# A change to a kernel

A Trainium2 kernel in Tile. Each change is traced through the code before it is run; then its result is given, and at the end why.

## The inputs

The reference program's inputs, by name, type and shape:

~~~text
x: float32 [6250, 256]
src: int32 [100000]
dst: int32 [100000]
edge_weight: float32 [100000]
L0_gnn_W_src: float32 [256, 256]
L0_gnn_gamma: float32 [256]
L0_gnn_beta: float32 [256]
L0_ffn_W1: float32 [256, 1024]
L0_ffn_b1: float32 [1024]
L0_ffn_Wg: float32 [1024, 8]
L0_ffn_bg: float32 [8]
L0_ffn_Wd: float32 [8, 1024, 256]
L0_ffn_bd: float32 [8, 256]
L1_gnn_W: float32 [256, 256]
L1_gnn_b: float32 [256]
L1_gnn_W1: float32 [256, 256]
L1_gnn_b1: float32 [256]
L1_gnn_W2: float32 [256, 256]
L1_gnn_b2: float32 [256]
L1_ffn_Wg: float32 [256, 8]
L1_ffn_bg: float32 [8]
L1_ffn_bias: float32 [8]
L1_ffn_W1: float32 [8, 256, 512]
L1_ffn_b1: float32 [8, 512]
L1_ffn_W2: float32 [8, 512, 256]
L1_ffn_b2: float32 [8, 256]
~~~

## The kernel

This version passes the check below. Parts that the changes do not touch are left out, as marked.

~~~python
from contextlib import ExitStack
import concourse.bass as bass
import concourse.tile as tile
from concourse import mybir
from concourse.ap import dram_disjoint_views
from concourse.bass import ds
from concourse._compat import with_exitstack
F16 = mybir.dt.float16
F32 = mybir.dt.float32
I32 = mybir.dt.int32
AF = mybir.ActivationFunctionType
OP = mybir.AluOpType
AX = mybir.AxisListType
ENG = mybir.EngineType
PSUM = bass.MemoryType.PSUM
DRAM = bass.MemoryType.DRAM
P = 128
NV = 6250
NT = 49
NP = NT * P
D = 256
E = 100000
EC = 896
EP = EC * P
NC = 784
CAP = 18
BCAP = CAP * P
NCH = 17
# ... lines 29 to 31 left out
WS = 64.0
IWS = 1.0 / WS
HID = 1024
NH = HID // P
EX = 8
EB = 32 + EX
NS0 = 56
FH = 512
NF = FH // P
WN = [(0, 9), (9, 21), (21, 32), (32, 42), (42, 49)]
NBM = 12
LAG = [4, 4, 4, 2, 2]
# ... lines 44 to 49 stand in the diff
DG = [8 * g + 1 for g in range(6)]
BATCH = [(0, 1), (1, 4), (4, 13)]
QR = [(g, min(g + 4, NT)) for g in range(0, NT, 4)]
def rows_at(idx):
    return bass.IndirectOffsetOnAxis(ap=idx, axis=0)
# ... lines 55 to 57 left out
def kernel_body(ctx: ExitStack, tc: tile.TileContext, a: dict, out: bass.AP, dbg=None):
    nc = tc.nc
    dbg = dbg or {}
    cst = ctx.enter_context(tc.tile_pool(name="cst", bufs=1))
    big = ctx.enter_context(tc.tile_pool(name="big", bufs=1))
    dram = ctx.enter_context(tc.tile_pool(name="dram", bufs=1, space=DRAM))
    stg = {}
    ident16 = cst.tile([P, P], F16, name="ident16")
    ident32 = cst.tile([P, P], F32, name="ident32")
# ... lines 67 to 69 left out
    eps = cst.tile([P, 1], F32, name="eps")
    iota_f = cst.tile([P, P], F32, name="iota_f")
    iota_2 = cst.tile([P, WD * NT, 2], F16, name="iota_2")
    iota_f16 = cst.tile([P, P], F16, name="iota_f16")
    thr = cst.tile([P, NT], F32, name="thr")
    thr_p = cst.tile([P, 1], F32, name="thr_p")
    part_f = cst.tile([P, 1], F32, name="part_f")
    nc.gpsimd.iota(part_f, pattern=[[0, 1]], base=0, channel_multiplier=1,
                   allow_small_or_imprecise_dtypes=True)
    row_e = cst.tile([P, 1], F32, name="row_e")
    rev8 = cst.tile([P, EX], F32, name="rev8")
    with tc.tile_pool(name="cini", bufs=1) as ci:
# ... lines 82 to 84 left out
        nc.vector.tensor_scalar(ident32, jp, 0.0, None, op0=OP.is_equal)
# ... lines 86 to 92 left out
    nc.gpsimd.iota(iota_f, pattern=[[1, P]], base=0, channel_multiplier=0,
                   allow_small_or_imprecise_dtypes=True)
# ... lines 95 to 97 left out
    iota_rep = iota_2[:, None, :P, :].to_broadcast([P, CAP // 2, P, 2])
# ... lines 99 to 104 left out
    xst = ctx.enter_context(ExitStack())
    x_sb = xst.enter_context(tc.tile_pool(name="xp", bufs=1, side="right")).tile([P, NT, D], F32, name="x_sb")
    dinv = big.tile([P, NT], F32, name="dinv")
    bns = ctx.enter_context(ExitStack())
    bnp = bns.enter_context(tc.tile_pool(name="bnp", bufs=1, side="right"))
# ... lines 110 to 115 left out
    feat_d = dram.tile([NP, 2 * D], F16, name="feat_d")
    src_d = dram.tile([EP], I32, name="src_d")
    dst_d = dram.tile([EP], I32, name="dst_d")
    deg_d = dram.tile([4 * len(DG), WB * WD], F32, name="deg_d")
    beg_d = dram.tile([NT * WB, 2], F32, name="beg_d")
    W1X = D + 8
# ... lines 122 to 129 stand in the diff
    rec_d = dram.tile([NT * STR, 4], F16, name="rec_d")
    cell_d = dram.tile([2 * NU * 64, 2], F32, name="cell_d")
    def split_weight(pool, src, kch, n, name):
        hi = pool.tile([P, kch, n], F16, name=name + "h")
        lo = pool.tile([P, kch, n], F16, name=name + "l")
        split_into(hi, lo, src, kch, n)
        return hi, lo
    def split_into(hi, lo, src, kch, n, pool_engine=False):
        v = src.rearrange("(k p) n -> p k n", p=P)
        step = max(1, 1024 // n)
        for k0 in range(0, kch, step):
            k1 = min(kch, k0 + step)
            st = stg["wt"].tile([P, 1024], F32, name="wstage")
            s = st[:, :(k1 - k0) * n].rearrange("p (k n) -> p k n", n=n)
            nc.sync.dma_start(s, v[:, k0:k1, :])
            nc.scalar.activation(hi[:, k0:k1], s, AF.Copy, scale=WS)
            if pool_engine:
                nc.gpsimd.tensor_scalar_mul(s, s, WS)
                nc.gpsimd.tensor_sub(lo[:, k0:k1], s, hi[:, k0:k1])
            else:
                nc.vector.scalar_tensor_tensor(lo[:, k0:k1], s, WS, hi[:, k0:k1], op0=OP.mult, op1=OP.subtract)
    def load_x(dst, g0, g1):
        f1 = min(g1, NT - 1)
        if g1 == NT:
            nc.vector.memset(dst[96:, f1 - g0, :], 0.0)
            nc.sync.dma_start(dst[:NV - f1 * P, f1 - g0, :], a['x'][f1 * P:NV, :])
        if f1 > g0:
            nc.sync.dma_start(dst[:, :f1 - g0, :], a['x'][g0 * P:f1 * P, :].rearrange("(t p) f -> p t f", p=P))
    def layer_norm(pool, srcs, dsts, mul=None, act=False):
        n = len(srcs)
        st = pool.tile([P, 4, 6], F32, name="ln_st")
        mv = pool.tile([P, 4, 2], F32, name="ln_mv")
        rs = pool.tile([P, 4], F32, name="ln_rs")
        for t in range(n):
            nc.vector.bn_stats(st[:, t, :], srcs[t])
        for t in range(n):
            nc.vector.bn_aggr(mv[:, t, :], st[:, t, :])
        nc.scalar.activation(rs[:, :n], mv[:, :n, 1], AF.Sqrt, bias=eps)
        nc.vector.reciprocal(rs[:, :n], rs[:, :n])
        if mul is not None:
            nc.vector.tensor_mul(rs[:, :n], rs[:, :n], mul)
        if act:
            nc.vector.scalar_tensor_tensor(mv[:, :n, 0], mv[:, :n, 0], -1.0, rs[:, :n], op0=OP.mult, op1=OP.mult)
        for t in range(n):
            if act:
                nc.scalar.activation(dsts[t], srcs[t], AF.Identity, bias=mv[:, t, 0:1], scale=rs[:, t:t + 1])
            else:
                nc.vector.tensor_scalar(dsts[t], srcs[t], mv[:, t, 0:1], rs[:, t:t + 1], op0=OP.subtract, op1=OP.mult)
    def split16(hl, src):
        nc.scalar.activation(hl[:, 0], src, AF.Copy)
        return nc.vector.tensor_sub(hl[:, 1], src, hl[:, 0])
    def rows_T(psp, src, dst):
        pt = psp.tile([P, 2, 2, P], F16, name="pt")
        for k in range(2):
            for s in range(2):
                nc.tensor.transpose(pt[:, k, s, :], src[:, s, k * P:(k + 1) * P], ident16)
        nc.scalar.activation(dst, pt, AF.Copy)
    def mm3(ps, terms, first=True, last=True):
        n = len(terms)
        for i, (lh, ll, rh, rl) in enumerate(terms):
            nc.tensor.matmul(ps, lh, rh, start=(first and i == 0), stop=False)
            nc.tensor.matmul(ps, lh, rl, start=False, stop=False)
# ... lines 192 to 198 stand in the diff
                if before is not None:
                    before(sl)
                low = sl.tile([P, P], F32, name="low")
                nc.vector.tensor_scalar(low, iota_f, part_f, None, op0=OP.is_lt)
                num = sl.tile([P, 1], F32, name="num")
                nc.vector.memset(num, 0.0)
                with tc.For_i(0, NC, 1) as c:
                    gi = sl.tile([P, 1], I32, name="gi")
                    ti = sl.tile([P, 1], I32, name="ti_")
                    nc.sync.dma_start(gi, gat_d[0:NC * P].rearrange("(p c) -> p c", p=P)[:, ds(c, 1)])
                    nc.sync.dma_start(ti, tgt_d[0:NC * P].rearrange("(p c) -> p c", p=P)[:, ds(c, 1)])
                    tf = sl.tile([P, 1], F32, name="tf_")
                    nc.vector.tensor_copy(tf, ti)
                    wt_ = sl.tile([P, 1], F32, name="wt_")
                    weight(sl, c, num, ti, wt_)
                    nc.vector.tensor_scalar_add(num, num, 1.0)
                    m = sl.tile([P, w], F32, name="m_")
                    nc.vector.memset(m, 0.0)
# ... lines 217 to 224 stand in the diff
                    if w > o:
                        nc.vector.tensor_copy(m[:, o:o + 1], wt_)
                    pt = slp.tile([P, P], F32, name="pt_")
                    nc.tensor.transpose(pt, tf.to_broadcast([P, P]), ident32)
                    same = sl.tile([P, P], F32, name="same")
                    nc.vector.tensor_scalar(same, pt, tf, None, op0=OP.is_equal)
# ... lines 231 to 236 left out
                    nc.vector.scalar_tensor_tensor(df, part_f, float(NP), tf, op0=OP.add, op1=OP.subtract)
                    nc.vector.scalar_tensor_tensor(df, df, dup, tf, op0=OP.mult, op1=OP.add)
# ... lines 239 to 241 left out
                    nc.gpsimd.indirect_dma_start(out=av, out_offset=None, in_=acc_d[:, :], in_offset=rows_at(ti[:, :1]))
                    nc.vector.tensor_add(av, av, pm)
                    nc.gpsimd.indirect_dma_start(out=acc_d[:, :], out_offset=rows_at(di[:, :1]), in_=av, in_offset=None)
                if after is not None:
                    after(sl, slp)
    flag3 = cst.tile([1, 1], I32, name="flag3")
    flag4 = cst.tile([1, 1], I32, name="flag4")
    def sort_edges(stk):
        so = stk.enter_context(tc.tile_pool(name="so", bufs=1))
# ... lines 251 to 253 left out
        sop = stk.enter_context(tc.tile_pool(name="sop", bufs=1, space=PSUM))
        with tc.tile_pool(name="zr", bufs=1) as zp:
# ... lines 256 to 259 left out
        val = so.tile([P, 4, NC], F16, name="val")
        with tc.tile_pool(name="sld", bufs=1) as sl:
            last = E - (P - 1) * NC
# ... lines 263 to 294 left out
        def step(u):
# ... lines 296 to 323 left out
            pb = sop.tile([NT, 2, 256], F32, name="s_pb")
# ... lines 325 to 331 left out
            for h in range(2):
                nc.gpsimd.indirect_dma_start(out=rec_d[:, :], out_offset=rows_at(at[:, h:h + 1]), in_=row[:, h, :],
                                             in_offset=None)
# ... lines 335 to 356 left out
    s1 = lnst.enter_context(tc.tile_pool(name="s1", bufs=3, side="right"))
    wsp = lnst.enter_context(tc.tile_pool(name="wsp", bufs=1, side="right"))
    wt = lnst.enter_context(tc.tile_pool(name="wts", bufs=2, side="right"))
    s1p = lnst.enter_context(tc.tile_pool(name="s1p", bufs=2, space=PSUM, side="right"))
    edg = gp0.enter_context(tc.tile_pool(name="edg", bufs=1))
# ... lines 362 to 372 left out
    with tc.tile_pool(name="zt0", bufs=1) as zp:
# ... lines 374 to 376 left out
    def features():
        stg["wt"] = wt
        wsh, wsl = split_weight(wsp, a['L0_gnn_W_src'], 2, D, "wsrc")
        for g0, g1 in QR:
# ... lines 381 to 383 left out
            for t in range(g0, g1):
                hl = s1.tile([P, 2, D], F16, name="hl")
                split16(hl, x_sb[:, t, :])
                hT = s1.tile([P, 2, 2, P], F16, name="hT")
# ... lines 388 to 390 left out
                ft = feat_sb[:, t]
# ... lines 392 to 399 left out
    NG, NW = len(DG), 4 * WB
# ... lines 401 to 403 left out
    with tc.tile_pool(name="ep", bufs=1) as ep, tc.tile_pool(name="epp", bufs=1, space=PSUM) as epp, \
            tc.tile_pool(name="dp", bufs=1) as dp, tc.tile_pool(name="dpp", bufs=1, space=PSUM) as dpp:
# ... lines 406 to 418 left out
        for _ in range(1):
            next(feats)
        row = ep.tile([NT, P], I32, name="row")
        nc.gpsimd.indirect_dma_start(out=row, out_offset=None, in_=dst_d.rearrange("(c k) -> c k", k=P),
                                     in_offset=rows_at(ci[:, :1]))
# ... lines 424 to 427 left out
        nc.vector.scalar_tensor_tensor(start, cf, float(P), off, op0=OP.mult, op1=OP.add)
# ... lines 429 to 448 left out
        nc.vector.tensor_scalar(cwf, pcw, float(P), None, op0=OP.mult)
        for _ in range(2):
# ... lines 451 to 454 left out
        for g in range(NG):
            nc.gpsimd.indirect_dma_start(out=rwi[:, g, :], out_offset=None, in_=dst_d.rearrange("(c k) -> c k", k=P),
                                         in_offset=rows_at(cwi[:, g:g + 1]))
# ... lines 458 to 461 left out
        nc.vector.tensor_scalar(nxi, cwf, float(P), None, op0=OP.add)
# ... lines 463 to 469 left out
        for g in range(NG):
            for t, v, ix in ((wsr[:, g, :], src_d, cwi), (wds[:, g, :], dst_d, cwi), (nxd[:, g:g + 1], dst_d, nxi)):
                nc.gpsimd.indirect_dma_start(out=t, out_offset=None, in_=v.rearrange("(n o) -> n o", o=1),
                                             in_offset=rows_at(ix[:, g:g + 1]))
        wsrc = ep.tile([NT, CAP, P], I32, name="wsrc")
        wdst = ep.tile([NT, CAP, P], I32, name="wdst")
        for k in range(CAP):
            for w, s in ((wsrc, src_d), (wdst, dst_d)):
                nc.gpsimd.indirect_dma_start(out=w[:, k, :], out_offset=None, in_=s.rearrange("(n o) -> n o", o=1),
                                             in_offset=rows_at(wi[:, k:k + 1]))
        for _ in range(4):
            next(feats)
        nc.gpsimd.indirect_dma_start(out=row, out_offset=None, in_=dst_d.rearrange("(n o) -> n o", o=1),
                                     in_offset=rows_at(wi[:, CAP:CAP + 1]))
        over = ep.tile([NT, 1], F32, name="over")
# ... lines 485 to 512 left out
        for _ in range(2):
# ... lines 514 to 516 left out
        nc.vector.tensor_scalar(ovw, ovw, float(WD), None, op0=OP.is_lt)
        for g in range(NG):
            nc.tensor.matmul(pfw, ovw[:, g:g + 1], ones32[:NW, 0:1], start=(g == 0), stop=(g == NG - 1))
        flag1 = edg.tile([1, 1], I32, name="flag1")
        nc.vector.tensor_scalar(flag1, pfw, bad1, 1.0, op0=OP.add, op1=OP.min)
# ... lines 522 to 544 left out
        nc.vector.scalar_tensor_tensor(cf1, dd, float(NT), ti1, op0=OP.mult, op1=OP.add)
# ... lines 546 to 550 left out
        for t16, res in ((lo16, slo1), (cl16, col1)):
            pt = dpp.tile([P, NG, NW], F16, name="pt16")
# ... lines 553 to 555 left out
    for _ in feats:
# ... lines 557 to 559 left out
    def left_out(pool, c, e, tgt, wt_):
# ... lines 561 to 571 left out
        nc.gpsimd.indirect_dma_start(out=bg, out_offset=None, in_=beg_d[:, :], in_offset=rows_at(bi[:, :1]))
# ... lines 573 to 578 left out
    def clear_more(pool):
        z = pool.tile([P, 2 * W1X], F32, name="z_")
        nc.vector.memset(z, 0.0)
        mv = more1_d.rearrange("(p n) c -> p (n c)", p=P)
        for q in range(0, (NP + P) * W1X // P, 2 * W1X):
            nc.sync.dma_start(mv[:, q:q + 2 * W1X], z)
    def add_more(pool, psp):
# ... lines 586 to 614 left out
    with tc.tile_pool(name="s2", bufs=2) as s2, tc.tile_pool(name="rows", bufs=10) as rows_p, \
            tc.tile_pool(name="s2p", bufs=2, space=PSUM) as s2p, tc.tile_pool(name="s2q", bufs=1, space=PSUM) as s2q:
        s_st = s2q.tile([P, 2, D], F32, name="s_st")
        s_sum, s_sq = s_st[:, 0], s_st[:, 1]
        def gathered(i, ps, pd):
            oh = s2.tile([P, CAP // 2, P, 2], F16, name="oh")
            nc.vector.tensor_tensor(oh, iota_rep, pairs(dstr[:, i // 2, :], P), op=OP.is_equal)
            for k in range(CAP):
                rt = rows_p.tile([P, 2 * D], F16, name="rt")
                nc.gpsimd.indirect_dma_start(out=rt, out_offset=None, in_=feat_d[:, :],
                                             in_offset=rows_at(src_i[:, k, i // 2:i // 2 + 1]))
# ... lines 626 to 667 left out
        for i in range(0, NT, 2):
# ... lines 669 to 671 left out
            if adj is not None:
                psd = s2p.tile([P, 2, D], F32, name="ps")
                work.append((dense(adj, psd.rearrange("p s f -> p (s f)")), NT))
            if i + 1 < NT:
                adj = s2.tile([P, NT, P], F16, name="adj", bufs=2)
                work.append((adjacency(i + 1, adj), 13))
            for k in range(CAP):
                for g, n in work:
                    for _ in range(n * (k + 1) // CAP - n * k // CAP):
                        next(g)
                if k == 8:
                    sort_step(i)
            for g, n in work:
                assert next(g, 1) == 1
            if i:
                finish(i - 1, psd, deg1[:, i // 2 - 1:i // 2])
            finish(i, ps, pd)
            if i + 1 < NT:
# ... lines 690 to 696 stand in the diff
        nc.vector.tensor_scalar_mul(sums, sums, 1.0 / NV)
        nc.vector.tensor_mul(m2, bn_mu, bn_mu)
        nc.vector.tensor_sub(bn_vr, bn_vr, m2)
    nc.scalar.activation(bn_vr, bn_vr, AF.Sqrt, bias=eps)
    nc.vector.reciprocal(bn_vr, bn_vr)
# ... lines 702 to 704 left out
    def bt(t, nb):
        return t[:, :, None].to_broadcast([P, nb, EX])
    def b8(t, nb):
        return t[:, None, :].to_broadcast([P, nb, EX])
    def first_max(pool, lg, n, nb):
# ... lines 710 to 713 left out
        nc.vector.tensor_tensor(t, lg, bt(m, nb), op=OP.is_equal)
# ... lines 715 to 717 left out
        nc.vector.tensor_tensor(o, b8(rev8, nb), bt(s, nb), op=OP.is_equal)
        return m, o
    def place(pool, keep, psp, picks, nb, ns, bufs=1):
# ... lines 721 to 733 left out
        pp = psp.tile([P, 2, EX], F32, name="py")
        nc.tensor.matmul(pp[:, 0, :], upper, cn, start=True, stop=True)
        nc.tensor.matmul(pp[:, 1, :], ones32, cn, start=True, stop=True)
        ti = pool.tile([P, EX], I32, name="ti")
        nc.vector.tensor_scalar(ti, pp[:, 1, :], 127.0, None, op0=OP.add)
        nc.vector.tensor_scalar(ti, ti, 7, None, op0=OP.logical_shift_right)
        tf = pool.tile([P, EX], F32, name="tf")
# ... lines 741 to 749 left out
        for i, pk in enumerate(picks):
# ... lines 751 to 756 left out
            res.append(pi)
        le = pool.tile([P, ns, EX], F32, name="tmp8")
        nc.vector.tensor_tensor(le, inc[:, None, :].to_broadcast([P, ns, EX]),
                                iota_f[:, :ns, None].to_broadcast([P, ns, EX]), op=OP.is_le)
        ef = keep.tile([P, ns], F32, name="ef", bufs=bufs)
        nc.vector.tensor_reduce(ef, le, axis=AX.X, op=OP.add)
        nc.vector.tensor_scalar_min(ef, ef, float(EX - 1))
# ... lines 764 to 766 left out
    def slots_of(pool, keep, psp, pos):
        ni = NT // 2 + 1
        pi = pool.tile([P, NT], I32, name="so_i")
        pq = pool.tile([P, 2, 2 * ni], F16, name="so_q")
        nc.vector.memset(pq, -1.0)
        nc.vector.tensor_scalar(pi, pos, 127, None, op0=OP.bitwise_and)
        nc.vector.tensor_copy(pq[:, 0, :NT], pi)
        nc.vector.tensor_scalar(pi, pos, 7, None, op0=OP.logical_shift_right)
        nc.vector.tensor_copy(pq[:, 1, :NT], pi)
        def hot(z, n, name):
            o = pool.tile([P, ni, n, 2], F16, name=name)
            nc.vector.tensor_tensor(o, iota_2[:, None, :n, :].to_broadcast([P, ni, n, 2]),
                                    pq[:, z].rearrange("p (a b) -> p a b", b=2)[:, :, None, :].to_broadcast([P, ni, n, 2]),
                                    op=OP.is_equal)
            return o
# ... lines 782 to 798 stand in the diff
            b1 = min(b0 + step, a1)
            rw = pool.tile([P, step, 2 * D], F16, name=tag)
            nc.sync.dma_start(rw[:, :b1 - b0], hr_d[b0 * P:b1 * P, :].rearrange("(q p) f -> p q f", p=P))
            for t in range(b0, b1):
                for i, ps in enumerate(poss):
                    nc.gpsimd.indirect_dma_start(out=hv[t * len(poss) + i], out_offset=rows_at(ps[:, t:t + 1]),
                                                 in_=rw[:, t - b0, :], in_offset=None)
    def logits_of(pool, lgr, parts, nb):
        lg = pool.tile([P, nb, EX], F32, name="lg")
        nc.vector.tensor_add(lg, lgr[:, :nb, :EX], lgr[:, :nb, EX:])
        nc.vector.scalar_tensor_tensor(lg, lg, IWS, b8(parts[0], nb), op0=OP.mult, op1=OP.add)
# ... lines 810 to 812 left out
    def bias_rows(pool, tmp, src, n, name, tag):
        f = tmp.tile([EB, n], F32, name=tag)
        nc.vector.memset(f, 0.0)
        nc.sync.dma_start(f[:EX], src)
        nc.sync.dma_start(f[32:], src)
        b = pool.tile([EB, n], F16, name=name)
        nc.scalar.activation(b, f, AF.Copy, scale=WS)
        nc.vector.scalar_tensor_tensor(b[32:], f[32:], WS, b[32:], op0=OP.mult, op1=OP.subtract)
        return b
    def expert_rows(pool, ef, ns, bufs=1):
# ... lines 823 to 832 left out
    def spilled(pool, c, num, tgt, wt_):
# ... lines 834 to 844 left out
        nc.vector.tensor_scalar(ki, ki, 3, 6, op0=OP.logical_shift_right, op1=OP.logical_shift_left)
        nc.vector.tensor_add(bi, bi, ki)
        bg = pool.tile([P, 2], F32, name="sp_s")
        nc.gpsimd.indirect_dma_start(out=bg, out_offset=None, in_=cell_d[:, :], in_offset=rows_at(bi[:, :1]))
        nc.vector.scalar_tensor_tensor(f, f, -float(STR), bg[:, 0:1], op0=OP.mult, op1=OP.add)
        nc.vector.tensor_add(f, f, sv[:, 0:1])
        nc.vector.tensor_scalar(f, f, float(BCAP), None, op0=OP.is_ge)
        nc.vector.tensor_scalar(sv[:, 0:1], sv[:, 0:1], float(CELL), None, op0=OP.is_ge)
        nc.vector.tensor_max(f, f, sv[:, 0:1])
        nc.vector.tensor_mul(wt_, sv[:, 1:2], f)
    add_edges(flag3[0:1, 0:1], moredeg_d, 8, None, dst_d, src_d, spilled)
    g3 = ctx.enter_context(tc.tile_pool(name="g3c", bufs=1))
    dsti = g3.tile([P, NT, CAP], I32, name="dsti")
    slo = g3.tile([P, NT, CAP], F16, name="slo")
    whl = g3.tile([P, 2, NT, CAP], F16, name="whl")
    def records(rc):
        for j in range(0, NT, 7):
            v = slice(j, j + 7)
            recs = rc.tile([P, 7, CAP, 4], F16, name="recs", bufs=2)
            rv = rec_d.rearrange("(j s) c -> j s c", s=STR)[j:j + 7]
            nc.sync.dma_start(recs[:, :, :NCH].rearrange("p j k c -> p j (k c)"),
                              rv[:, :NCH * P, :].rearrange("j (p k) c -> p j (k c)", p=P))
            nc.sync.dma_start(recs[:, :, NCH:].rearrange("p j k c -> p j (k c)"),
# ... lines 868 to 877 stand in the diff
        mdeg = rc.tile([P, NT, 8], F32, name="mdeg")
        nc.sync.dma_start(mdeg, moredeg_d[:NP, :].rearrange("(t p) c -> p t c", p=P))
        nc.vector.tensor_copy(dinv, mdeg[:, :, 0])
        yield
    def degrees(rc, pd):
        for i in range(NT):
            for k0 in range(0, CAP, 6):
                oh = rc.tile([P, 3, P, 2], F16, name="ohd", bufs=2)
                nc.vector.tensor_tensor(oh, iota_2[:, None, :P, :].to_broadcast([P, 3, P, 2]),
                                        slo[:, i, k0:k0 + 6].rearrange("p (a b) -> p a b", b=2)[:, :, None, :].to_broadcast([P, 3, P, 2]),
                                        op=OP.is_equal)
# ... lines 889 to 891 left out
            yield
        dg = rc.tile([P, NT], F32, name="dg")
        dm = rc.tile([P, NT], F32, name="dm")
        nc.vector.scalar_tensor_tensor(dg, dinv, 1.0, pd[:, :, 0], op0=OP.add, op1=OP.add)
        nc.vector.tensor_add(dg, dg, pd[:, :, 1])
        nc.vector.tensor_scalar(dm, dg, 0.0, None, op0=OP.is_gt)
        nc.vector.tensor_scalar_max(dg, dg, 1e-30)
# ... lines 899 to 907 stand in the diff
        b1T = fc.tile([P, NH], F32, name="b1T")
        nc.sync.dma_start(b1T, a['L0_ffn_b1'].rearrange("(c p) -> p c", p=P))
        wg = small_w(fc, a['L0_ffn_Wg'], NH, "wg")
        bgb = fc.tile([P, EX], F32, name="bgb")
        nc.sync.dma_start(bgb, bcast_rows(a['L0_ffn_bg'], EX))
        lgr = fc.tile([P, NT, 16], F32, name="lgr")
        prob = fc.tile([P, NT], F32, name="prob")
        def up(pool, psp, hT, c, n, bufs):
            ph = psp.tile([P, 512], F32, name="ph")
            mm3(ph[:, :n], [(w1h[:, k, c * P:(c + 1) * P], w1l[:, k, c * P:(c + 1) * P], hT[:, k, 0, :n], hT[:, k, 1, :n])
                            for k in range(2)])
            hf = fw.tile([P, 512], F32, name="hf")
            nc.scalar.activation(hf[:, :n], ph[:, :n], AF.Gelu, bias=b1T[:, c:c + 1], scale=IWS)
            hh = pool.tile([P, 2, 512], F16, name="hh", bufs=bufs)
            if c % 2:
                split16(hh[:, :, :n], hf[:, :n])
# ... lines 924 to 927 left out
        wd = fc.tile([P, EX, 2, NH, D], F16, name="wd")
        with tc.tile_pool(name="f0p", bufs=2, space=PSUM) as fp, tc.tile_pool(name="f0t", bufs=1) as ft:
            mvs = ft.tile([P, NT, 2], F32, name="mvs")
            def batch_norm(batch):
                for b0, b1 in batch:
                    xt = ft.tile([P, 4, D], F32, name="xt", bufs=2)
                    st = ft.tile([P, 4, 6], F32, name="ln_st", bufs=2)
                    load_x(xt, b0, b1)
                    for t in range(b0, b1):
                        nc.vector.tensor_mul(x_sb[:, t, :], x_sb[:, t, :], bn_vr)
                        (nc.gpsimd if t > 3 else nc.vector).tensor_add(x_sb[:, t, :], x_sb[:, t, :], bn_mu)
                        nc.vector.scalar_tensor_tensor(x_sb[:, t, :], x_sb[:, t, :], 0.0, xt[:, t - b0, :], op0=OP.max, op1=OP.add)
                        nc.vector.bn_stats(st[:, t - b0, :], x_sb[:, t, :])
                        nc.vector.bn_aggr(mvs[:, t, :], st[:, t - b0, :])
                    yield
                v = slice(batch[0][0], batch[-1][1])
                nc.scalar.activation(mvs[:, v, 1], mvs[:, v, 1], AF.Sqrt, bias=eps)
                nc.vector.reciprocal(mvs[:, v, 1], mvs[:, v, 1])
            ahead = iter([x for bat in BATCH[1:] for x in [batch_norm(QR[bat[0]:bat[1]])]])
            for _ in batch_norm(QR[BATCH[0][0]:BATCH[0][1]]):
                pass
            current = None
            recs = records(ft)
            for gi, (b0, b1) in enumerate(QR):
# ... lines 952 to 964 stand in the diff
                        lo, hi = BATCH[k - 1]
                        if gi == lo:
                            current = next(ahead)
                        m = BATCH[k][1] - BATCH[k][0]
                        with tc.issue_after(last.ins):
                            for _ in range(m * (gi - lo + 1) // (hi - lo) - m * (gi - lo) // (hi - lo)):
# ... lines 971 to 978 stand in the diff
                    for q in range(b1 - b0):
                        for s in range(2):
                            nc.tensor.matmul(pl[:, q, :], hh[:, s, q * P:(q + 1) * P],
# ... lines 982 to 984 left out
                nc.vector.tensor_copy(lgr[:, b0:b1, :], pl[:, :b1 - b0, :])
            for e in range(EX):
                split_into(wd[:, e, 0], wd[:, e, 1], a['L0_ffn_Wd'][e], NH, D, True)
            lg = logits_of(ft, lgr, [bgb], NT)
            mx = ft.tile([P, NT], F32, name="mx")
# ... lines 990 to 992 left out
            m, oh = first_max(ft, lg, 0, NT)
            nc.vector.tensor_reduce(prob, lg, axis=AX.X, op=OP.add)
            nc.vector.reciprocal(prob, prob)
# ... lines 996 to 1003 stand in the diff
            degs = degrees(rc, rp.tile([P, NT, 2], F32, name="pd3"))
            z3 = fd.tile([P, D], F32, name="z3")
# ... lines 1006 to 1027 stand in the diff
                    ev = nc.values_load(eid[0:1, s:s + 1], engines=[ENG.DVE], min_val=0, max_val=EX - 1,
                                        skip_runtime_bounds_check_because="clamped above")
                    we = fd.tile([P, 2, NH, D], F16, name="we", bufs=2)
                    nc.vector.tensor_copy(we.rearrange("p s c n -> p (s c n)"),
                                          wd[:, ds(ev, 1)].rearrange("p o s c n -> p (o s c n)"))
                    py = fp.tile([P, D], F32, name="py")
                    nc.tensor.matmul(py, e1h[:, s:s + 1].to_broadcast([EB, P]), bdh, start=True, stop=False)
# ... lines 1035 to 1062 stand in the diff
            for i in range(NT):
                sf = ov.tile([P, 3], F32, name="ov_s")
# ... lines 1065 to 1071 stand in the diff
                ps = ovp.tile([P, 2, D], F32, name="ov_p")
                nc.tensor.matmul(ps.rearrange("p s f -> p (s f)"), oh[:, 0], rt, start=True, stop=False)
                nc.tensor.matmul(ps[:, 0], oh[:, 1], rt[:, :D], start=False, stop=True)
                tm = ov.tile([P, D], F32, name="ov_t")
# ... lines 1076 to 1082 stand in the diff
        stg["wt"] = wt
        wwh = lc.tile([P, 2, D], F16, name="wwh")
        wwl = lc.tile([P, 2, D], F16, name="wwl")
        bT = lc.tile([P, 2], F32, name="bT")
# ... lines 1087 to 1093 left out
        for c in range(2):
            for k in range(2):
                nc.tensor.transpose(pw[:, c, k * P:(k + 1) * P], wf[:, k, c * P:(c + 1) * P], ident32)
        nc.scalar.activation(tl[:, 0], pw, AF.Copy, scale=WS)
        nc.vector.scalar_tensor_tensor(tl[:, 1], pw, WS, tl[:, 0], op0=OP.mult, op1=OP.subtract)
# ... lines 1099 to 1103 left out
        nc.vector.scalar_tensor_tensor(bl[:, 1], bb[:, 0], WS, bl[:, 0], op0=OP.mult, op1=OP.subtract)
        for m in range(2):
            v = slice(m * P, (m + 1) * P)
            pm = lp.tile([P, D], F32, name="py")
# ... lines 1108 to 1110 left out
            pb = lp.tile([P, 1], F32, name="py")
# ... lines 1112 to 1120 left out
        b1h = bias_rows(lc, fw, a['L1_ffn_b1'], FH, "b1h", "hf1")
        b2h = bias_rows(lc, fw, a['L1_ffn_b2'], D, "b2h", "hf1")
        y1 = [dram.tile([(2 * (a1 - a0) + EX - 1) * P, D], F32, name=f"y1_{w}") for w, (a0, a1) in enumerate(WN)]
        hr1 = [dram.tile([(a1 - a0) * P, 2 * D], F16, name=f"hr1_{w}") for w, (a0, a1) in enumerate(WN)]
# ... lines 1125 to 1130 left out
        def conv(w, b0, b1, lgr):
            n = (b1 - b0) * P
            a0 = WN[w][0]
            cur = gw.tile([P, 2, 2, 512], F16, name="act3", bufs=3)
            for i in range(b0, b1):
                ohh = gw.tile([P, CAP // 2, P, 2], F16, name="ohh")
                nc.vector.tensor_tensor(ohh, iota_rep, pairs(slo[:, i, :], P), op=OP.is_equal)
                ohl = gw.tile([P, CAP // 2, P, 2], F16, name="ohl")
                nc.vector.tensor_mul(ohl, ohh, pairs(whl[:, 1, i, :], P))
                nc.vector.tensor_mul(ohh, ohh, pairs(whl[:, 0, i, :], P))
                ps = lp.tile([P, 2, D], F32, name="ps")
                pf = ps.rearrange("p s f -> p (s f)")
# ... lines 1143 to 1153 stand in the diff
                    yield
                tm = gw.tile([P, D], F32, name="tm3")
                nc.vector.tensor_add(tm, ps[:, 1], own)
                nc.vector.tensor_add(tm, ps[:, 0], tm)
                al = gw.tile([P, 2, D], F16, name="al")
                nc.scalar.activation(al[:, 0], tm, AF.Copy, scale=dinv[:, i:i + 1])
                nc.vector.scalar_tensor_tensor(al[:, 1], tm, dinv[:, i:i + 1], al[:, 0], op0=OP.mult, op1=OP.subtract)
                rows_T(lp, al, cur[:, :, :, (i - b0) * P:(i - b0 + 1) * P])
            nx = gw.tile([P, 2, 2, 512], F16, name="act3", bufs=3)
            for c in range(2):
# ... lines 1164 to 1167 left out
                nc.scalar.activation(hf[:, :n], ph[:, :n], AF.Relu, bias=bT[:, c:c + 1], scale=IWS)
                split16(nx[:, c, :, :n], hf[:, :n])
            cur = nx
            xs = [gw.tile([P, D], F32, name="x4", bufs=4) for i in range(b0, b1)]
# ... lines 1172 to 1178 stand in the diff
                nc.vector.tensor_add(x, x, b2b)
                nc.sync.dma_start(x4_d[i * P:(i + 1) * P, :], x)
            hn = [gw.tile([P, D], F32, name="hn3", bufs=4) for i in range(b0, b1)]
            layer_norm(fw, xs, hn)
            pl = lp.tile([P, 4, 16], F32, name="py")
            for q in range(b1 - b0):
                rw = gw.tile([P, 2, D], F16, name="rw1")
                split16(rw, hn[q])
                nc.sync.dma_start(hr1[w][(b0 + q - a0) * P:(b0 + q - a0 + 1) * P, :], rw.rearrange("p s f -> p (s f)"))
                hT = fw.tile([P, 2, 2, P], F16, name="hT1")
                rows_T(lp, rw, hT)
                for i in range(4):
                    nc.tensor.matmul(pl[:, q, :], hT[:, i // 2, i % 2, :], wg[:, i // 2].rearrange("p s e -> p (s e)"),
                                     start=(q == 0 and i == 0), stop=(i == 3), skip_group_check=True)
            nc.vector.tensor_copy(lgr[:, b0 - a0:b1 - a0, :], pl[:, :b1 - b0, :])
        def experts(w, lgr):
# ... lines 1195 to 1199 left out
            nc.vector.scalar_tensor_tensor(lg, o1, -3.0e38, lg, op0=OP.mult, op1=OP.add)
            m2, o2 = first_max(rg, lg, 1, nb)
            wt2 = fw.tile([P, 2, NBM], F32, name="wt2", bufs=3)
# ... lines 1203 to 1211 left out
            for s in range(ns):
                rw = fw.tile([P, 2, D], F16, name="rw3", bufs=4)
                nc.sync.dma_start(rw.rearrange("p s f -> p (s f)"), hs1[w % 3][s * P:(s + 1) * P, :])
                hT = fw.tile([P, 2, 2, P], F16, name="hTs")
# ... lines 1216 to 1237 left out
                py = lp.tile([P, D], F32, name="py")
# ... lines 1239 to 1244 left out
                yt = fw.tile([P, D], F32, name="yt1")
# ... lines 1246 to 1248 left out
            for t in range(nb):
# ... lines 1250 to 1252 left out
                for i in range(2):
                    yr = fw.tile([P, D], F32, name="yr", bufs=4)
# ... lines 1255 to 1260 left out
        queue, seen = [], 0
# ... lines 1262 to 1306 left out
~~~

## The check

Each version is built for the chip and then run in the instruction-level simulator with its race detector on. The run must end, and the outputs must be finite and agree with the reference within bounds. A version can fail by a data race, a semaphore race, a deadlock, NaN or inf, wrong values, a read of memory that it has not written, or a refusal by the build. The simulator fills memory that was never written with NaN and refuses most reads of bytes that still belong to an earlier tile. Tile gives a tile its slot at its first write; tiles of one tag take their slots in the order in which the code first writes them, while other ready work may be reordered; a deadlock over slots is found when the kernel is built.

## Change 1, to the kernel above

~~~diff
--- before.py
+++ after.py
@@ -44,6 +44,10 @@
 PACE = 1.0
 SLOW = 1.0
 NSM = 2 * NBM + EX - 1
+RB = 6
+DPS = 3
+GD = 4
+FIN = (4, 7, 10, 12, 13)
 WB = 26
 WD = 5
 NGB = 25
@@ -122,8 +126,9 @@
     more1_d = dram.tile([NP + P, W1X], F32, name="more1_d")
     moredeg_d = dram.tile([NP + P, 8], F32, name="moredeg_d")
     more3_d = dram.tile([NP + P, D], F32, name="more3_d")
-    y3_d = dram.tile([NP, 2 * D], F16, name="y3_d")
-    x3_d = dram.tile([NP, D], F32, name="x3_d")
+    y3_d = dram.tile([2 * (NP + P), D], I32, name="y3_d")
+    y3_v = y3_d.rearrange("(n s) f -> n s f", s=2)
+    y3_h = y3_d[:, :].bitcast(F16)
     x4_d = dram.tile([NP, D], F32, name="x4_d")
     rank_d = dram.tile([P * NC], F16, name="rank_d")
     wgt_d = dram.tile([P * NC], F32, name="wgt_d")
@@ -192,7 +197,7 @@
             nc.tensor.matmul(ps, ll, rh, start=False, stop=(last and i == n - 1))
     def pairs(v, n):
         return v.rearrange("p (a b) -> p a b", b=2)[:, :, None, :].to_broadcast([P, CAP // 2, n, 2])
-    def add_edges(flag, acc_d, w, rows_d, gat_d, tgt_d, weight, before=None, after=None):
+    def add_edges(flag, acc_d, w, rows_d, gat_d, tgt_d, weight, before=None, after=None, shift=0):
         fv = nc.values_load(flag, min_val=0, max_val=1, skip_runtime_bounds_check_because="a comparison's result")
         with tc.If(fv > 0):
             with tc.tile_pool(name="sl", bufs=1) as sl, tc.tile_pool(name="slp", bufs=1, space=PSUM) as slp:
@@ -217,8 +222,10 @@
                     o = 0
                     if rows_d is not None:
                         o = D
+                        if shift:
+                            nc.vector.tensor_scalar(gi, gi, shift, None, op0=OP.logical_shift_left)
                         rt = sl.tile([P, 2, D], F16, name="rt_")
-                        nc.gpsimd.indirect_dma_start(out=rt.rearrange("p s f -> p (s f)"), out_offset=None, in_=rows_d[:, :],
+                        nc.gpsimd.indirect_dma_start(out=rt.rearrange("p s f -> p (s f)"), out_offset=None, in_=rows_d,
                                                      in_offset=rows_at(gi[:, :1]))
                         nc.vector.tensor_add(m[:, :D], rt[:, 0], rt[:, 1])
                         nc.vector.tensor_scalar_mul(m[:, :D], m[:, :D], wt_)
@@ -690,7 +697,7 @@
                 sort_step(i + 1)
         sort_end()
         nc.vector.tensor_copy(sums, s_st)
-    add_edges(flag1[0:1, 0:1], more1_d, W1X, feat_d, src_d, dst_d, left_out, clear_more, add_more)
+    add_edges(flag1[0:1, 0:1], more1_d, W1X, feat_d[:, :], src_d, dst_d, left_out, clear_more, add_more)
     gp0.close()
     with tc.tile_pool(name="bnt", bufs=1) as bnt:
         m2 = bnt.tile([P, D], F32, name="m2")
@@ -782,17 +789,22 @@
         hi = hot(1, NS0, "so_h")
         val = pool.tile([P, 2, ni, NS0, 2], F16, name="so_v")
         nc.vector.tensor_scalar(val[:, 0], hi, part_f, None, op0=OP.mult)
-        nc.vector.tensor_mul(val[:, 1], hi, iota_f16[:, :2 * ni].rearrange("p (a b) -> p a b", b=2)[:, :, None, :]
+        nc.vector.tensor_mul(val[:, 1], hi, iota_f16[:, 1:2 * ni + 1].rearrange("p (a b) -> p a b", b=2)[:, :, None, :]
                              .to_broadcast([P, ni, NS0, 2]))
         lo = hot(0, P, "so_l")
+        dump = pool.tile([P, 1], F32, name="so_d")
+        nc.vector.tensor_scalar_add(dump, part_f, float(NP + P))
         pt = psp.tile([P, 2, NS0], F32, name="py")
         for t in range(NT):
             nc.tensor.matmul(pt, lo[:, t // 2, :, t % 2], val[:, :, t // 2, :, t % 2], start=(t == 0), stop=(t == NT - 1))
         tf = pool.tile([P, NS0], F32, name="so_f")
-        nc.vector.tensor_copy(tf, pt[:, 0])
+        nc.vector.tensor_scalar(tf, pt[:, 1], 0.0, dump, op0=OP.is_equal, op1=OP.mult)
+        nc.vector.tensor_add(tf, tf, pt[:, 0])
         tok = keep.tile([P, NS0], I32, name="so_t")
-        nc.vector.scalar_tensor_tensor(tok, pt[:, 1], float(P), tf, op0=OP.mult, op1=OP.add)
-        return tok
+        tk = pool.tile([P, NS0], F32, name="so_k")
+        nc.vector.tensor_scalar(tk, pt[:, 1], float(P), None, op0=OP.mult)
+        last = nc.vector.scalar_tensor_tensor(tok, tk, float(-P), tf, op0=OP.add, op1=OP.add)
+        return tok, last
     def dispatch(pool, hr_d, hs_d, poss, a0, a1, step, tag):
         hv = dram_disjoint_views(hs_d[:, :], (a1 - a0) * len(poss))
         for b0 in range(a0, a1, step):
@@ -868,10 +880,10 @@
                               rv[:, NCH * P:BCAP, :].rearrange("j (p k) c -> p j (k c)", p=P))
             ti = rc.tile([P, 7, CAP], I32, name="ri", bufs=2)
             nc.vector.tensor_copy(ti, recs[:, :, :, 0])
-            nc.vector.tensor_scalar(dsti[:, v], ti, 7, None, op0=OP.bitwise_and)
+            nc.vector.tensor_scalar(dsti[:, v], ti, 7, 1, op0=OP.bitwise_and, op1=OP.logical_shift_left)
             nc.vector.tensor_scalar(ti, ti, 3, None, op0=OP.logical_shift_right)
             nc.vector.tensor_copy(slo[:, v], ti)
-            nc.vector.scalar_tensor_tensor(dsti[:, v], recs[:, :, :, 1], 8.0, dsti[:, v], op0=OP.mult, op1=OP.add)
+            nc.vector.scalar_tensor_tensor(dsti[:, v], recs[:, :, :, 1], 16.0, dsti[:, v], op0=OP.mult, op1=OP.add)
             nc.vector.tensor_copy(whl[:, 0, v], recs[:, :, :, 2])
             nc.vector.tensor_copy(whl[:, 1, v], recs[:, :, :, 3])
             yield
@@ -899,9 +911,10 @@
         nc.scalar.activation(dg, dg, AF.Sqrt)
         nc.vector.reciprocal(dg, dg)
         nc.vector.tensor_mul(dinv, dg, dm)
-    hr_d = dram.tile([NP, 2 * D], F16, name="hr_d")
+    hr_d = dram.tile([NP + P, 2 * D], I32, name="hr_d")
+    prob_d = dram.tile([NP + P, 1], F32, name="prob_d")
+    dinv_d = dram.tile([NP + P, 1], F32, name="dinv_d")
     hs1 = [dram.tile([NSM * P, 2 * D], F16, name=f"hs1_{w}") for w in range(3)]
-    y_d = dram.tile([NS0 * P, D], F32, name="y_d")
     with tc.tile_pool(name="f0c", bufs=1) as fc, tc.tile_pool(name="f0", bufs=2) as fw, tc.tile_pool(name="wt0", bufs=2) as wt:
         stg["wt"] = wt
         w1h, w1l = split_weight(fc, a['L0_ffn_W1'], 2, HID, "w1")
@@ -952,13 +965,13 @@
                 n = (b1 - b0) * P
                 if gi > 3:
                     next(recs, 0)
-                hn = ft.tile([P, 4, D], F32, name="hn4", bufs=2)
-                for t in range(b0, b1):
-                    nc.vector.tensor_scalar(hn[:, t - b0, :], x_sb[:, t, :], mvs[:, t, 0:1], mvs[:, t, 1:2], op0=OP.subtract, op1=OP.mult)
                 rw = fw.tile([P, 4, 2, D], F16, name="rw4")
                 hT = fw.tile([P, 2, 2, 512], F16, name="hT")
                 for q in range(b1 - b0):
-                    last = split16(rw[:, q], hn[:, q, :])
+                    t = b0 + q
+                    hn = ft.tile([P, D], F32, name="hn4", bufs=3)
+                    nc.vector.tensor_scalar(hn, x_sb[:, t, :], mvs[:, t, 0:1], mvs[:, t, 1:2], op0=OP.subtract, op1=OP.mult)
+                    last = split16(rw[:, q], hn)
                     rows_T(fp, rw[:, q], hT[:, :, :, q * P:(q + 1) * P])
                 for k in range(1, len(BATCH)):
                     if BATCH[k - 1][0] <= gi < BATCH[k - 1][1]:
@@ -971,8 +984,9 @@
                                 next(current)
                         if gi == hi - 1:
                             assert next(current, 1) == 1
-                nc.sync.dma_start(hr_d[b0 * P:b1 * P, :].rearrange("(q p) f -> p q f", p=P),
+                nc.sync.dma_start(hr_d[b0 * P:b1 * P, :D].bitcast(F16).rearrange("(q p) f -> p q f", p=P),
                                   rw[:, :b1 - b0].rearrange("p q s f -> p q (s f)"))
+                nc.sync.dma_start(hr_d[b0 * P:b1 * P, D:].bitcast(F32).rearrange("(q p) f -> p q f", p=P), x_sb[:, b0:b1, :])
                 pl = fp.tile([P, 4, 16], F32, name="py")
                 for c in range(NH):
                     hh = up(ft, fp, hT, c, n, 2)
@@ -996,8 +1010,15 @@
             nc.vector.tensor_mul(prob, prob, m)
             (pos,), ef0, eid = place(ft, fc, fp, [oh], NT, NS0)
         with tc.tile_pool(name="sl0", bufs=1) as sl0, tc.tile_pool(name="sl0p", bufs=1, space=PSUM) as fp:
-            tok = slots_of(sl0, fc, fp, pos)
+            tok, placed = slots_of(sl0, fc, fp, pos)
         bns.close()
+        xst.close()
+        def by_rows(psp, src, dst, scale=1.0):
+            pt = psp.tile([P, P], F32, name="py")
+            nc.tensor.transpose(pt[:NT, :], src, ident32)
+            r = fc.tile([NT, P], F32, name="by_r")
+            nc.scalar.activation(r, pt[:NT, :], AF.Copy, scale=scale)
+            nc.sync.dma_start(dst[:NP, :].rearrange("(t p) o -> t (p o)", p=P), r)
         bdh, e1h = bias_rows(fc, fw, a['L0_ffn_bd'], D, "bdh", "hf"), expert_rows(fc, ef0, NS0)
         with tc.tile_pool(name="f0q", bufs=2, space=PSUM) as fp, tc.tile_pool(name="f0d", bufs=1) as fd, \
                 tc.tile_pool(name="rc", bufs=1) as rc, tc.tile_pool(name="rcp", bufs=1, space=PSUM) as rp:
@@ -1006,22 +1027,53 @@
             z1 = fd.tile([P, 2 * D], F16, name="z1")
             nc.vector.memset(z3, 0.0)
             nc.vector.memset(z1, 0.0)
+            for d in (prob_d, dinv_d):
+                nc.sync.dma_start(d[NP:, :], z3[:, 0:1])
+            nc.sync.dma_start(hr_d[NP:, :].bitcast(F32).rearrange("p (s f) -> p s f", s=2), z3[:, None, :].to_broadcast([P, 2, D]))
+            by_rows(fp, prob, prob_d, IWS)
             zeros = [(more3_d[q * P:(q + 5) * P, :], z3, 5) for q in range(0, NP // P + 1, 5)]
             for h in hs1:
                 zeros += [(h[q * P:min(q + 5, NSM) * P, :], z1, min(5, NSM - q)) for q in range(0, NSM, 5)]
             zi = iter(zeros)
-            for b0 in range(0, NS0, 4):
+            y3_s = dram_disjoint_views(y3_d.rearrange("(n s) f -> n (s f)", s=2), NS0)
+            mv = fd.tile([P, NS0, 2], F32, name="mv3")
+            st = fd.tile([P, 6], F32, name="st3")
+            def normed(groups):
+                v = slice(4 * groups[0][0], 4 * groups[-1][0] + 4)
+                nc.scalar.activation(mv[:, v, 1], mv[:, v, 1], AF.Sqrt, bias=eps)
+                nc.vector.reciprocal(mv[:, v, 1], mv[:, v, 1])
+                for g, rw in groups:
+                    dv = fd.tile([P, 4], F32, name="dv", bufs=2)
+                    for q in range(4):
+                        nc.gpsimd.indirect_dma_start(out=dv[:, q:q + 1], out_offset=None, in_=dinv_d[:, :],
+                                                     in_offset=rows_at(tok[:, 4 * g + q:4 * g + q + 1]))
+                    nc.vector.tensor_mul(dv, dv, mv[:, 4 * g:4 * g + 4, 1])
+                    for q in range(4):
+                        hn = fd.tile([P, D], F32, name="hn4", bufs=2)
+                        nc.vector.tensor_scalar(hn, rw[:, q, 1].bitcast(F32), mv[:, 4 * g + q, 0:1], dv[:, q:q + 1],
+                                                op0=OP.subtract, op1=OP.mult)
+                        split16(rw[:, q, 0].bitcast(F16).rearrange("p (s f) -> p s f", s=2), hn)
+                        nc.gpsimd.indirect_dma_start(out=y3_s[4 * g + q], out_offset=rows_at(tok[:, 4 * g + q:4 * g + q + 1]),
+                                                     in_=rw[:, q].rearrange("p s f -> p (s f)"), in_offset=None)
+                    yield
+            held, todo = [], iter(())
+            for g in range(NS0 // 4):
+                b0 = 4 * g
                 for _ in range(len(zeros) // 10 + 1 if b0 >= 8 else 0):
                     for d, z, n in [x for x in [next(zi, None)] if x]:
                         tc.keep_in_program_order(nc.sync.dma_start(d.rearrange("(r p) f -> p r f", p=P),
                                                                    z[:, None, :].to_broadcast([P, n, z.shape[1]])))
-                rw = fw.tile([P, 4, 2, D], F16, name="rw4")
+                rw = fd.tile([P, 4, 2, D], I32, name="row4", bufs=RB)
+                pb = fd.tile([P, 4], F32, name="pb", bufs=2)
                 for q in range(4):
                     nc.gpsimd.indirect_dma_start(out=rw[:, q].rearrange("p s f -> p (s f)"), out_offset=None, in_=hr_d[:, :],
                                                  in_offset=rows_at(tok[:, b0 + q:b0 + q + 1]))
+                for q in range(4):
+                    nc.gpsimd.indirect_dma_start(out=pb[:, q:q + 1], out_offset=None, in_=prob_d[:, :],
+                                                 in_offset=rows_at(tok[:, b0 + q:b0 + q + 1]))
                 hT = fw.tile([P, 2, 2, 512], F16, name="hT")
                 for q in range(4):
-                    rows_T(fp, rw[:, q], hT[:, :, :, q * P:(q + 1) * P])
+                    rows_T(fp, rw[:, q, 0].bitcast(F16).rearrange("p (s f) -> p s f", s=2), hT[:, :, :, q * P:(q + 1) * P])
                 hh = [up(fd, fp, hT, c, 512, 8) for c in range(NH)]
                 for q in range(4):
                     s = b0 + q
@@ -1035,28 +1087,27 @@
                     v = slice(q * P, (q + 1) * P)
                     mm3(py, [(hh[c][:, 0, v], hh[c][:, 1, v], we[:, 0, c, :], we[:, 1, c, :]) for c in range(NH)],
                         first=False)
-                    yt = fd.tile([P, D], F32, name="yt", bufs=2)
-                    nc.scalar.activation(yt, py, AF.Copy, scale=IWS)
-                    nc.sync.dma_start(y_d[s * P:(s + 1) * P, :], yt)
-                    next(degs, 0)
-            for _ in degs:
+                    x3 = rw[:, q, 1].bitcast(F32)
+                    nc.vector.scalar_tensor_tensor(x3, py, pb[:, q:q + 1], x3, op0=OP.mult, op1=OP.add)
+                    nc.vector.bn_stats(st, x3)
+                    nc.vector.bn_aggr(mv[:, s, :], st)
+                    for _ in range(DPS):
+                        with tc.issue_after(placed.ins):
+                            next(degs, 0)
+                    if q % 2:
+                        next(todo, 0)
+                held.append((g, rw))
+                if g == GD:
+                    for _ in degs:
+                        pass
+                    by_rows(fp, dinv, dinv_d)
+                if g in FIN:
+                    for _ in todo:
+                        pass
+                    todo, held = normed(held), []
+            for _ in todo:
                 pass
-        with tc.tile_pool(name="y3", bufs=2) as yp:
-            for g0, g1 in QR:
-                for t in range(g0, g1):
-                    yr = yp.tile([P, D], F32, name="yr", bufs=8)
-                    nc.gpsimd.indirect_dma_start(out=yr, out_offset=None, in_=y_d[:, :], in_offset=rows_at(pos[:, t:t + 1]))
-                    nc.vector.scalar_tensor_tensor(x_sb[:, t, :], yr, prob[:, t:t + 1], x_sb[:, t, :],
-                                                   op0=OP.mult, op1=OP.add)
-                hn = yp.tile([P, 4, D], F32, name="hn4")
-                layer_norm(yp, [x_sb[:, t, :] for t in range(g0, g1)], [hn[:, t - g0, :] for t in range(g0, g1)], dinv[:, g0:g1], act=True)
-                yl = yp.tile([P, 4, 2, D], F16, name="yl")
-                for t in range(g0, g1):
-                    split16(yl[:, t - g0], hn[:, t - g0, :])
-                n = g1 - g0
-                nc.sync.dma_start(y3_d[g0 * P:g1 * P, :].rearrange("(t p) f -> p t f", p=P), yl[:, :n].rearrange("p t s f -> p t (s f)"))
-                nc.sync.dma_start(x3_d[g0 * P:g1 * P, :].rearrange("(t p) f -> p t f", p=P), x_sb[:, g0:g1, :])
-    xst.close()
+            assert not held
     full = nc.values_load(flag4[0:1, 0:1], min_val=0, max_val=1, skip_runtime_bounds_check_because="a comparison's result")
     with tc.If(full > 0):
         with tc.tile_pool(name="ov", bufs=2) as ov, tc.tile_pool(name="ovp", bufs=2, space=PSUM) as ovp:
@@ -1065,7 +1116,7 @@
                 nc.vector.tensor_copy(sf[:, 0:1], slo[:, i, NCH:])
                 nc.vector.tensor_copy(sf[:, 1:3], whl[:, :, i, NCH])
                 rt = ov.tile([P, 2 * D], F16, name="ov_r")
-                nc.gpsimd.indirect_dma_start(out=rt, out_offset=None, in_=y3_d[:, :], in_offset=rows_at(dsti[:, i, NCH:]))
+                nc.gpsimd.indirect_dma_start(out=rt, out_offset=None, in_=y3_h, in_offset=rows_at(dsti[:, i, NCH:]))
                 oh = ov.tile([P, 2, P], F16, name="ov_o")
                 for z in range(2):
                     nc.vector.tensor_scalar(oh[:, z], iota_f, sf[:, 0:1], sf[:, 1 + z:2 + z], op0=OP.is_equal, op1=OP.mult)
@@ -1076,7 +1127,7 @@
                 nc.vector.tensor_copy(tm, ps[:, 1])
                 nc.vector.tensor_add(tm, ps[:, 0], tm)
                 nc.sync.dma_start(more3_d[i * P:(i + 1) * P, :], tm)
-    add_edges(flag3[0:1, 0:1], more3_d, D, y3_d, dst_d, src_d, spilled)
+    add_edges(flag3[0:1, 0:1], more3_d, D, y3_h, dst_d, src_d, spilled, shift=1)
     with tc.tile_pool(name="lc", bufs=1) as lc, tc.tile_pool(name="g3", bufs=2) as gw, tc.tile_pool(name="f1", bufs=2) as fw, \
             tc.tile_pool(name="wt1", bufs=2) as wt, \
             tc.tile_pool(name="g3r", bufs=16) as gr, tc.tile_pool(name="rtg", bufs=1) as rg, tc.tile_pool(name="lp", bufs=2, space=PSUM) as lp:
@@ -1143,11 +1194,11 @@
                 own = gr.tile([P, D], F32, name="rt3")
                 nc.sync.dma_start(own, more3_d[i * P:(i + 1) * P, :])
                 rt = gr.tile([P, 2 * D], F16, name="rt3")
-                nc.sync.dma_start(rt, y3_d[i * P:(i + 1) * P, :])
+                nc.sync.dma_start(rt, y3_v[i * P:(i + 1) * P, 0, :].bitcast(F16))
                 nc.tensor.matmul(pf, ident16, rt, start=True, stop=False)
                 for k in range(NCH):
                     rt = gr.tile([P, 2 * D], F16, name="rt3")
-                    nc.gpsimd.indirect_dma_start(out=rt, out_offset=None, in_=y3_d[:, :],
+                    nc.gpsimd.indirect_dma_start(out=rt, out_offset=None, in_=y3_h,
                                                  in_offset=rows_at(dsti[:, i, k:k + 1]))
                     nc.tensor.matmul(pf, ohh[:, k // 2, :, k % 2], rt, start=False, stop=False)
                     gate[0] = nc.tensor.matmul(ps[:, 0], ohl[:, k // 2, :, k % 2], rt[:, :D], start=False, stop=(k == NCH - 1))
@@ -1172,7 +1223,7 @@
             for i in range(b0, b1):
                 q = slice((i - b0) * P, (i - b0 + 1) * P)
                 x = xs[i - b0]
-                nc.sync.dma_start(x, x3_d[i * P:(i + 1) * P, :])
+                nc.sync.dma_start(x, y3_v[i * P:(i + 1) * P, 1, :].bitcast(F32))
                 py = lp.tile([P, D], F32, name="py")
                 mm3(py, [(cur[:, k, 0, q], cur[:, k, 1, q], w2h[:, k, :], w2l[:, k, :]) for k in range(2)])
                 nc.vector.scalar_tensor_tensor(x, py, IWS, x, op0=OP.mult, op1=OP.add)
~~~

### Trace

1. The hunks in order.
- Constants: RB=6, DPS=3, GD=4, FIN=(4,7,10,12,13).
- `y3_d` becomes I32 [2*(NP+P), D], with views `y3_v` and `y3_h`; `x3_d` goes.
- `add_edges` gains `shift` on `gi`; `rows_d` arrives as an access pattern.
- `slots_of`: tile number stored plus one, new `dump` and `tk`, returns `last`.
- `records`: `dsti` doubled.
- `hr_d` becomes I32 [NP+P, 2D]; new `prob_d`, `dinv_d`; `y_d` goes.
- Tag `hn4` in `ft`: [P, D], bufs=3. A second DMA stores `x_sb` into `hr_d[:, D:]`.
- `xst.close()` moves up; `by_rows` uses PSUM tag `py` and SBUF tag `by_r`.
- Expert loop: pad rows, `y3_s`, `mv3`, `st3`, `normed`, tags `row4`, `pb`, `dv`, `hn4`.
- Pool `y3` and its loop go; five reads move to `y3_h` or `y3_v`.

2. Layout of `y3_d`. It has 2*6400 = 12800 rows of 256 I32, 1024 bytes each. `y3_h` gives rows of 512 F16, which matches `rt` [P, 2D] F16. Node n has its split pair in row 2n and its fp32 x in row 2n+1. `rw[:, q, 0]` holds the pair and `rw[:, q, 1]` holds x, so the scattered 512 I32 fill `y3_v[n, 0]` and `y3_v[n, 1]`, as `conv` reads them.

3. Doubled indices. The old `dsti` was (ti&7) + 8*r1. The new one is ((ti&7)<<1) + 16*r1, exactly twice that, at most 2*6271 = 12542, below 12800. Both ops of the fused instruction are bit ops, a legal pair. In `add_edges`, `gi` is loaded afresh on each trip before `logical_shift_left`, so the shift does not compound. `ti` and `di` address `acc_d` and stay unshifted.

4. Value of `tok` for a filled slot. A token at partition p of tile t gives `pt[:, 0]` = p and `pt[:, 1]` = t+1, from `iota_f16[:, 1:51]`. Then `tf` = 0*dump + p, `tk` = 128(t+1), and `tok` = 128t + p. For t=48, p=127 this is 6271. Each new instruction takes one tensor input from PSUM; `dump` is a pointer scalar.

5. Value of `tok` for an empty slot. NS0*P = 7168 slots hold 6272 tokens, so 896 are empty. There `pt` is 0, `tf` = `dump` = p + 6400, `tk` = 0, and `tok` = 6272 + p. That lies in 6272..6399, inside `hr_d`, `prob_d`, `dinv_d` and the 6400-row scatter view. Within one column of `tok` each partition names its own row, so no index repeats inside one indirect DMA.

6. Are the gathered rows written? `hr_d[:NP, :D]` comes from `rw4` and `hr_d[:NP, D:]` from `x_sb`, over all of QR. `hr_d[NP:]` is zeroed across 512 words from `z3`. `prob_d[NP:]` and `dinv_d[NP:]` are zeroed from `z3[:, 0:1]`. `by_rows` transposes [128, 49] to [49, 128] and stores row t*128+p. An empty slot then has `pb` = 0, x3 = 0, variance 0, sqrt(eps) finite, `dv` = 0 and `hn` = 0, so no NaN arises.

7. Do two scatters write the same DRAM row? Each expert's run is padded to a multiple of 128 (`ti` = (count+127)>>7), so up to 8 slot columns are partly empty and trailing columns may be wholly empty. With 896 empty slots over 128 partitions, each partition has on average 7, so some partition p is empty in at least two columns. Both `y3_s[s]` and `y3_s[s']` then write row 6272+p. `dram_disjoint_views` declares these views disjoint, so Tile places no wait between them. The Trainium skill, "DMA: Bandwidth & Descriptors", states that two DMAs through one queue are not ordered and that only the completion semaphore orders them. The scatters within one `normed` call read different `rw[:, q]`, and no printed wait links one to the next. The overlap is certain, and both write zeros. In `dispatch` the views are fed by `poss`, whose rows are distinct, so its declaration is true and this one is false. The body of `dram_disjoint_views` is not printed.

8. Slots of `row4`, bufs=6. g=0..4 take five slots, and at the end of g=4 `todo` = normed(0..4). In g=5 the sixth slot is taken; `next(todo)` at q=1 and q=3 finishes groups 0 and 1. g=6 reuses group 0's slot and finishes 2 and 3. g=7 reuses 1's and finishes 4. Live groups at the start of g=8 are 5, 6, 7, 8; at g=11 they are 8..11; at g=13 they are 11, 12, 13. After g=13 the last `todo` is drained and `held` is empty. Every release is traced before the write that needs the slot, so no cycle forms here.

9. Is `dinv` final before `dinv_d`? By the end of g=3, `degs` has had 4*4*3 = 48 calls. The 49th in g=4 ends the loop over i, and the 50th runs the tail that writes `dinv`. `by_rows(fp, dinv, dinv_d)` follows at g == GD, before `normed` first runs in g=5. The single `by_r` slot is freed by the DMA to `prob_d`.

10. `mv3` slices. The calls cover 0:20, 20:32, 32:44, 44:52 and 52:56; each column is written by `bn_aggr` before its Sqrt and transformed once. `st3` is one tile rewritten per slot, with Tile ordering write against read. `split16` overwrites `rw[:, q, 0]` after `rows_T` has read it, on the same tile.

11. Arithmetic. Old: y*IWS*prob + x, normalised and scaled by `dinv`. New: `py` * (prob*IWS) + x, then (x3 − mean) * (dinv * rstd). These agree up to rounding.

12. `tc.issue_after(placed.ins)` adds an edge from the DVE instructions of `degrees` to the write of `tok`, which depends on nothing in `degs`; it forms no cycle.

13. Space. PSUM `fp` keeps tags `pt`, `ph`, `py` at 2 bufs, 6 banks, plus `pd3` in one; `by_rows` adds no tag. In SBUF `row4` adds 6*8192 = 49152 bytes, `hn4` 2048, `mv3` 448, `by_r` 512, and `yt` frees 2048. `xst.close()` frees 49*1024 = 50176 bytes before `f0d` opens, so that phase grows little. In `ft`, `hn4` falls from 8192 to 3072 bytes, while `by_r` and the later tags of `fc` add little. The last printed read of `x_sb` is the store to `hr_d`, ahead of the close.

14. Reads of `y3_d`. Every node 0..6271 holds exactly one slot, so all rows below 12544 are written. The gathers name the whole `y3_h` but fetch only even rows below 12544; pad rows of a partition with no empty slot would stay unwritten and are not indexed. Ordering of readers after writes through the views has the same form as `hs1` after `dispatch`, and depends on the unprinted helper.

15. Weighing. Shapes, slots, indices and values close in steps 2 to 6 and 8 to 13. The one open fault is step 7: unordered scatters onto rows 6272..6399 of the paired view, an overlap that the slot count makes certain. The values would still be right, since both write zeros to rows nobody reads. The forecast is that the race detector reports a write-write race in DRAM on `y3_d`; a pass remains possible if it takes the declared disjointness as given.

Verdict before the run: it fails with a data race (chance of passing: 42 in 100).

### Result

The version failed with a data race.

~~~text
RaceCondition: Single-core race (core 0)
WRITE(y3_d_120) without proper synchronization with prior op WRITE(y3_d_120) that updates DMASW4_49 to 1536, but this WRITE only waited on DMASW4_49 >= 1520. Both are SDMA packets (numbered per (queue, engine) ring, over the whole run, in the order their producers registered them): prior is packet #753 on SWDGE queue 0 (qPoolDynamic) engine 8; current is packet #760 on SWDGE queue 0 (qPoolDynamic) engine 8: same ring (engine 8), but no packet from #753 up to (not including) #760 carries DMB or WB, and a bit on the later packet itself orders nothing before it. Remedy: DMB or WB on the earlier p [cut]
Prior Instruction I-17987 :  PL DMACopy wait:S[DVE_49]>=2508 out=[dt.int32@y3_d_120_set:[[512, 6400], [1, 512]]] in=[dt.int32@row4_16919_set+1536:[[2048, 128], [1, 512]], dt.int32@so_t_13881_set+27:[[56, 128], [1, 1]], R[Pool_last_index_17985]] queue=qPoolDynamic mode=Copy oob_is_err=True cce_op=AluOpType.bypass single_packet=False ant_dge_precooked=False  update:S[DMASW4_49]+=16
Current Instruction I-18233 :  PL DMACopy wait:S[DVE_49]>=2521 out=[dt.int32@y3_d_120_set:[[512, 6400], [1, 512]]] in=[dt.int32@row4_17290_set+512:[[2048, 128], [1, 512]], dt.int32@so_t_13881_set+29:[[56, 128], [1, 1]], R[Pool_last_index_18231]] queue=qPoolDynamic mode=Copy oob_is_err=True cce_op=AluOpType.bypass single_packet=False ant_dge_precooked=False  update:S[DMASW3_49]+=16
~~~

## Trying a fix

Step 7 found it. The prior I-17987 scatters by `so_t` column 27, the current I-18233 by column 29; it waits for `DMASW4_49` 1520, not 1536. Empty slots need their own row per column in `y3_d`; gathers may keep sharing 6272 + p.

~~~diff
--- before.py
+++ after.py
@@ -127,5 +127,5 @@
     moredeg_d = dram.tile([NP + P, 8], F32, name="moredeg_d")
     more3_d = dram.tile([NP + P, D], F32, name="more3_d")
-    y3_d = dram.tile([2 * (NP + P), D], I32, name="y3_d")
+    y3_d = dram.tile([2 * (NP + NS0 * P), D], I32, name="y3_d")
     y3_v = y3_d.rearrange("(n s) f -> n s f", s=2)
     y3_h = y3_d[:, :].bitcast(F16)
@@ -804,6 +804,10 @@
         tk = pool.tile([P, NS0], F32, name="so_k")
         nc.vector.tensor_scalar(tk, pt[:, 1], float(P), None, op0=OP.mult)
-        last = nc.vector.scalar_tensor_tensor(tok, tk, float(-P), tf, op0=OP.add, op1=OP.add)
-        return tok, last
+        nc.vector.scalar_tensor_tensor(tok, tk, float(-P), tf, op0=OP.add, op1=OP.add)
+        sp = pool.tile([P, NS0], F32, name="so_e")
+        nc.vector.scalar_tensor_tensor(sp, pt[:, 1], 0.0, iota_f[:, :NS0], op0=OP.is_equal, op1=OP.mult)
+        own = keep.tile([P, NS0], I32, name="so_w")
+        last = nc.vector.scalar_tensor_tensor(own, sp, float(P), tok, op0=OP.mult, op1=OP.add)
+        return tok, own, last
     def dispatch(pool, hr_d, hs_d, poss, a0, a1, step, tag):
         hv = dram_disjoint_views(hs_d[:, :], (a1 - a0) * len(poss))
@@ -1011,5 +1015,5 @@
             (pos,), ef0, eid = place(ft, fc, fp, [oh], NT, NS0)
         with tc.tile_pool(name="sl0", bufs=1) as sl0, tc.tile_pool(name="sl0p", bufs=1, space=PSUM) as fp:
-            tok, placed = slots_of(sl0, fc, fp, pos)
+            tok, put, placed = slots_of(sl0, fc, fp, pos)
         bns.close()
         xst.close()
@@ -1054,5 +1058,5 @@
                                                 op0=OP.subtract, op1=OP.mult)
                         split16(rw[:, q, 0].bitcast(F16).rearrange("p (s f) -> p s f", s=2), hn)
-                        nc.gpsimd.indirect_dma_start(out=y3_s[4 * g + q], out_offset=rows_at(tok[:, 4 * g + q:4 * g + q + 1]),
+                        nc.gpsimd.indirect_dma_start(out=y3_s[4 * g + q], out_offset=rows_at(put[:, 4 * g + q:4 * g + q + 1]),
                                                      in_=rw[:, q].rearrange("p s f -> p (s f)"), in_offset=None)
                     yield
~~~

An empty slot of column s now writes row 6272 + 128s + p, at most 13439 of 13440; filled slots keep their token's row, so the 56 scatters are truly disjoint. Gathers still read the zeroed pad rows. The new risks are 224 bytes more in `fc` through the crowded expert loop, and an ordering fault between the scatters and the readers in `conv` that the first race hid. Both seem less likely than a pass. Chance of passing: 77 in 100.

The patched version passed the check.

The run confirms that distinct rows per column end the race, and the patch adds no wait between the scatters; the patched version was not run on a chip. It cures the fault: the declared disjointness now holds, provided filled slots name distinct tokens, which rests on the left-out lines of `place`. It gives up DRAM, 26880 rows in `y3_d` in place of 12800, and SBUF for `so_w` and `so_e`. The feared ordering fault between the scatters and `conv` did not show.

## Why change 1 failed

Two DMA writes to the same bytes must be ordered, as by a wait for the first's full completion count; the message also names a barrier bit on the earlier packet. A shared ring alone does not order them. The message and the Trainium skill, "DMA: Bandwidth & Descriptors", both say that last point. Before the change, plain stores filled `y3_d` over separate row ranges, with no scatter.

By the code both writers carry zeros (`pb`, x3 and `dv` are 0), so either order leaves the same bytes on a chip.

The trace in hindsight. Steps 5 and 7 decided it. Step 4 is false in "Each new instruction takes one tensor input from PSUM": the write of `dump` and the final write of `tok` take none.

The result settles step 15's doubt: the detector reports the pair despite the declaration, and the missing wait that step 7 inferred from the unprinted helper is real. The bound 12542 (steps 3, 14), one slot per node (step 14) and the distinct `poss` rows (step 7) rested on left-out lines. Step 14's gathers, which name all of `y3_h`, stand unchanged in the patched version, and it passed. The runs showed no second fault.

To carry over. When indirect scatters go through `dram_disjoint_views`, check that the index rows differ across all the DMAs and not only within one, unless something else orders the DMAs that share a row; look above all at the dump rows given to empty slots. A dump row chosen per partition alone repeats as soon as one partition is empty in two columns.
